# A change to a kernel

A Trainium2 kernel in Tile. Each change is traced through the code before it is run; then its result is given, and at the end why.

## The inputs

From the reference program:

~~~python
kernel_name = 'mk_adj_preln_d4_adj_512_44c83b'
~~~

The reference program's inputs, by name, type and shape:

~~~text
x: float32 [3327, 512]
adj: int32 [3327, 3327]
L0_gnn_W: float32 [512, 512]
L0_gnn_a_src: float32 [8, 64]
L0_gnn_a_dst: float32 [8, 64]
L1_gnn_W: float32 [512, 512]
L1_gnn_a_l: float32 [4, 128]
L1_gnn_a_r: float32 [4, 128]
L2_gnn_W: float32 [512, 512]
L2_gnn_attn: float32 [1024, 1]
L3_gnn_W: float32 [8, 512, 64]
L3_gnn_a: float32 [8, 128]
~~~

## The kernel

This version passes the check below. Parts that the changes do not touch are left out, as marked.

~~~python
import itertools
from contextlib import ExitStack
import concourse.bass as bass
import concourse.tile as tile
from concourse import mybir
from concourse.ap import dram_disjoint_views
from concourse.masks import make_identity
from concourse._compat import with_exitstack
F32 = mybir.dt.float32
U8 = mybir.dt.uint8
BF16 = mybir.dt.bfloat16
I32 = mybir.dt.int32
AF = mybir.ActivationFunctionType
OP = mybir.AluOpType
AX = mybir.AxisListType
P = 128
SLOPE = 0.2
EPS = 1e-5
TINY = 1e-37
HEADS = [8, 4, 1, 8]
SELF = [True, True, False, False]
ELU = [False, True, True, False]
BANK = 512
KMAX = 40
SEGS = 16
CAPS = [36, 25, 23, 22, 21, 21, 20, 20, 19, 19, 18, 18, 17, 17, 17, 16, 16, 15, 15, 15, 14, 14, 13, 13, 12, 11]
BOOST = 4096.0
# ... lines 28 to 34 stand in the diff
def tile_gat_dense(ctx: ExitStack, tc: tile.TileContext, x, adjT, ws, avs, out):
    nc = tc.nc
    N, F = adjT.shape[0], x.shape[1]
    NT = (N + P - 1) // P
    KC = F // P
    NL = len(HEADS)
    HF = F // 2
    def rows(t):
        return min(P, N - t * P)
    def width(blks):
        return len(blks) * P
    def split(n):
        cuts = [(NT * i + n - 1) // n for i in range(n + 1)]
        return [list(range(a, b)) for a, b in zip(cuts, cuts[1:])]
    EARLY = 1
    CHUNKS = [split(2), split(2), split(6), split(2)]
    WMAX = max(len(b) for c in CHUNKS for b in c) * P
    const = ctx.enter_context(tc.tile_pool(name="const", bufs=1))
    wpool = ctx.enter_context(tc.tile_pool(name="wpool", bufs=1))
    vpool = ctx.enter_context(tc.tile_pool(name="vpool", bufs=NT + EARLY))
    cpool = ctx.enter_context(tc.tile_pool(name="cpool", bufs=2))
    xpool = ctx.enter_context(tc.tile_pool(name="xpool", bufs=15))
    apool = ctx.enter_context(tc.tile_pool(name="apool", bufs=3))
    mpool = ctx.enter_context(tc.tile_pool(name="mpool", bufs=4))
    epool = ctx.enter_context(tc.tile_pool(name="epool", bufs=3))
    work = ctx.enter_context(tc.tile_pool(name="work", bufs=2))
    small = ctx.enter_context(tc.tile_pool(name="small", bufs=4))
    dram = ctx.enter_context(tc.tile_pool(name="dram", bufs=1, space=bass.MemoryType.DRAM))
    ps_o = ctx.enter_context(tc.tile_pool(name="ps_o", bufs=5, space=bass.MemoryType.PSUM))
    ps_t = ctx.enter_context(tc.tile_pool(name="ps_t", bufs=1, space=bass.MemoryType.PSUM))
    ps_v = ctx.enter_context(tc.tile_pool(name="ps_v", bufs=1, space=bass.MemoryType.PSUM))
    ident = const.tile([P, P], F32, name="ident")
    make_identity(nc, ident)
# ... lines 68 to 71 left out
    loops_d = [dram.tile([rows(t), NT * P], U8, name=f"loops_{t}") for t in range(NT)]
    plain_d = [dram.tile([rows(t), NT * P], U8, name=f"plain_{t}") for t in range(NT)]
    x_d = [[x[t * P:t * P + rows(t), :] for t in range(NT)]]
    for l in range(1, NL):
        x_d.append([dram.tile([rows(t), F], F32, name=f"x_{l}_{t}") for t in range(NT)])
    x_d.append([out[t * P:t * P + rows(t), :] for t in range(NT)])
    def first_mask(t, blks):
        p, c0, wd = rows(t), blks[0] * P, width(blks)
        a = epool.tile([P, WMAX], I32, name="a", tag="e")
        real = min(N - c0, wd)
        nc.sync.dma_start(a[:p, :real], adjT[t * P:t * P + p, c0:c0 + real])
        m = mpool.tile([P, WMAX], U8, name="m")
        nc.vector.tensor_scalar(m[:p, :real], a[:p, :real], 0.0, None, OP.is_gt)
        if real < wd:
            nc.gpsimd.memset(m[:p, real:wd], 1)
# ... lines 87 to 107 left out
    class Layer:
        def __init__(self, l):
            self.l, self.H, self.D = l, HEADS[l], F // HEADS[l]
            H, D = self.H, self.D
            self.DV = D + 1 if H > 1 else D
            self.w = wpool.tile([P, KC, 2, HF + 8], F32, name="w")
            for s in range(2):
                nc.scalar.dma_start(self.w[:, :, s, :HF],
                                    ws[l][:, s * HF:(s + 1) * HF].rearrange("(k p) n -> p k n", p=P))
            for s in range(2):
                av = work.tile([P, F], F32, name="av", tag="xn")
                nc.scalar.dma_start(av, bass.AP(tensor=avs[l].tensor, offset=avs[l].offset + s * F,
                                                ap=[[0, P], [1, F]]))
                for k in range(KC):
                    prod = work.tile([P, F], F32, name="prod", tag="y")
                    nc.vector.tensor_mul(prod.rearrange("p (s n) -> p s n", s=2),
                                         self.w[:, k, :, :HF],
                                         av.rearrange("p (s n) -> p s n", s=2))
                    nc.vector.tensor_reduce(self.w[:, k, s, HF:HF + H],
                                            prod.rearrange("p (h d) -> p h d", d=D), AX.X, OP.add)
            self.ab = cpool.tile([P, NT, 2, 8], F32, name="ab")
            nc.gpsimd.memset(self.ab, 0.0)
            self.c = cpool.tile([P, NT, 8], F32, name="c")
            self.hs = cpool.tile([P, NT, KC], F32, name="hs")
            self.aT = dram.tile([NT * H, P], F32, name=f"aT_{l}")
            self.vs = [None] * NT
        def project(self, t, xt):
            l, H, D, p = self.l, self.H, self.D, rows(t)
# ... lines 136 to 139 left out
            ve = small.tile([P, 1], F32, name="ve")
# ... lines 141 to 146 left out
            for k in range(KC):
                nc.tensor.transpose(pt[:, k, :p], xn[:p, k * P:(k + 1) * P], ident[:p, :p])
            hT = work.tile([P, KC, P], F32, name="hT")
            nc.scalar.activation(hT[:, :, :p], pt[:, :, :p], AF.Relu)
            if not SELF[l]:
                nc.vector.tensor_reduce(self.hs[:, t, :], hT[:, :, :p], AX.X, OP.add)
            pv = ps_v.tile([P, 2, BANK], F32, name="pv")
# ... lines 154 to 157 left out
            nc.scalar.activation(self.c[:p, t, :H], pv[:p, 1, HF:HF + H], AF.Exp, scale=SLOPE)
            nc.scalar.activation(self.ab[:p, t, :, :H], pv[:p, :, HF:HF + H], AF.Exp, scale=1.0 - SLOPE)
            v = vpool.tile([P, 9 * 65], F32, name="v")
            if H == 1:
                nc.vector.tensor_scalar(v[:p, :F].rearrange("p (s n) -> p s n", s=2), pv[:p, :, :HF],
                                        self.c[:p, t, 0:1], None, OP.mult)
            else:
                vh = v[:p, :H * (D + 1)].rearrange("p (h d) -> p h d", h=H)
                nc.vector.tensor_tensor(
                    vh[:, :, :D].rearrange("p (s h) d -> p s h d", s=2),
                    pv[:p, :, :HF].rearrange("p s (h d) -> p s h d", d=D),
                    self.c[:p, t, :H].rearrange("p (s h) -> p s h", s=2).unsqueeze(3)
                    .to_broadcast([p, 2, H // 2, D]), OP.mult)
                nc.gpsimd.tensor_copy(vh[:, :, D], self.c[:p, t, :H])
                if H == 8:
                    nc.gpsimd.memset(v[:, H * (D + 1):], 0.0)
            self.vs[t] = v
        def targets(self, tiles):
            H = self.H
            n = len(tiles) * H
            flat = work.tile([P, P], F32, name="flat")
            nc.gpsimd.tensor_copy(flat[:, :n].rearrange("p (t h) -> p t h", h=H),
                                  self.ab[:, tiles[0]:tiles[-1] + 1, 0, :H])
            pt = ps_t.tile([P, KC, P], F32, name="pt")
            nc.tensor.transpose(pt[:n, 0, :], flat[:, :n], ident)
            aTs = work.tile([P, P], F32, name="aTs")
            nc.vector.tensor_copy(aTs[:n], pt[:n, 0, :])
            nc.sync.dma_start(self.aT[tiles[0] * H:tiles[0] * H + n, :], aTs[:n])
        def target_row(self, h, blks):
            a = apool.tile([P, WMAX], F32, name="arow")
            src = bass.AP(tensor=self.aT.tensor, offset=self.aT.offset + (blks[0] * self.H + h) * P,
                          ap=[[0, P], [self.H * P, len(blks)], [1, P]])
            nc.sync.dma_start(a[:, :len(blks) * P].rearrange("p (t n) -> p t n", n=P), src)
            return a
        def mean(self):
            hm = small.tile([P, KC], F32, name="hm")
            nc.vector.tensor_reduce(hm, self.hs.rearrange("p t k -> p k t"), AX.X, OP.add)
            nc.vector.tensor_scalar(hm, hm, 1.0 / N, None, OP.mult)
            pv = ps_v.tile([P, 2, BANK], F32, name="pv")
            for s in range(2):
                for k in range(KC):
                    nc.tensor.matmul(pv[:, s, :HF], hm[:, k:k + 1].to_broadcast([P, P]),
                                     self.w[:, k, s, :HF], start=(k == 0), stop=(k == KC - 1))
# ... lines 201 to 209 stand in the diff
        th = work.tile([P, F], F32, name="th", bufs=1)
        nc.scalar.activation(th[:r, :wd], neg[:r, :wd], AF.Tanh, scale=0.5)
        nc.scalar.activation(neg[:r, :wd], neg[:r, :wd], AF.Exp)
        nc.vector.scalar_tensor_tensor(th[:r, :wd], neg[:r, :wd], 1.0, th[:r, :wd], OP.add, OP.mult)
        nc.vector.scalar_tensor_tensor(y[:r, :wd], y[:r, :wd], 0.0, th[:r, :wd], OP.max, OP.add)
    def attend(L, blks, heads, per_bank, xs, us, mean, first):
        l, H, D, DV = L.l, L.H, L.D, L.DV
        wd = width(blks)
        arows = [L.target_row(h, blks) for h in heads]
        every = [(h, b) for h in heads for b in blks]
        slots = [every[i:i + per_bank] for i in range(0, len(every), per_bank)]
        po = [ps_o.tile([P, BANK], F32, name="po") for _ in slots]
        where = {hb: (o, i * DV) for o, s in zip(po, slots) for i, hb in enumerate(s)}
        acc = None
        if H == 1:
            acc = work.tile([P, 5 * P], F32, name="acc", bufs=1)
            nc.gpsimd.memset(acc[:, :wd], 0.0)
        for t in range(NT):
            p = rows(t)
            m = first_mask(t, blks) if first else load_mask(l, t, blks)
            for h, arow in zip(heads, arows):
                e = epool.tile([P, WMAX], F32, name="e")
                nc.scalar.activation(e[:p, :wd], arow[:p, :wd], AF.Relu, bias=-1.0,
                                     scale=L.ab[:p, t, 1, h:h + 1])
                nc.vector.scalar_tensor_tensor(e[:p, :wd], e[:p, :wd], 1.0, m[:p, :wd], OP.add, OP.mult)
                if acc is not None:
                    nc.vector.scalar_tensor_tensor(acc[:p, :wd], e[:p, :wd], L.c[:p, t, h:h + 1],
                                                   acc[:p, :wd], OP.mult, OP.add)
                for b in blks:
                    o, o0 = where[h, b]
                    e0 = (b - blks[0]) * P
                    dst, mov = o[:, o0:o0 + DV], L.vs[t][:p, h * DV:(h + 1) * DV]
                    if H == 8:
                        dst = twice(dst, per_bank * DV - o0)
                        mov = twice(mov, (H - h) * DV)
                    nc.tensor.matmul(dst, e[:p, e0:e0 + P], mov,
                                     start=(t == 0 and o0 == 0), stop=(t == NT - 1),
                                     skip_group_check=True)
        den1 = None
        if acc is not None:
            den1 = ps_v.tile([P, 2, BANK], F32, name="pv")
            for i, b in enumerate(blks):
                nc.tensor.matmul(den1[:, 0, i:i + 1], acc[:, i * P:(i + 1) * P], ones, start=(i == 0),
                                 stop=True, skip_group_check=True)
        for o, slot in zip(po, slots):
            n = len(slot)
            if den1 is not None:
                i0 = slot[0][1] - blks[0]
                den = den1[:, 0, i0:i0 + n]
            else:
                den = o[:, :n * DV].rearrange("p (b d) -> p b d", d=DV)[:, :, D]
# ... lines 261 to 263 left out
            else:
                for i, (h, b) in enumerate(slot):
                    if h == 0:
                        nc.vector.tensor_scalar(us[b][:rows(b)], den[:rows(b), i:i + 1], 0.0, None, OP.is_equal)
                nc.vector.tensor_scalar_max(rden[:, :n], den, TINY)
                nc.vector.reciprocal(rden[:, :n], rden[:, :n])
            for i, (h, b) in enumerate(slot):
                r = rows(b)
                xc = xs[b][:r, h * D:(h + 1) * D]
                num = o[:r, i * DV:i * DV + D]
                if ELU[l]:
                    y = work.tile([P, F], F32, name="y")
                    nc.vector.tensor_scalar(y[:r, :D], num, rden[:r, i:i + 1], None, OP.mult)
                    if not SELF[l]:
                        nc.vector.scalar_tensor_tensor(y[:r, :D], mean[:r, h * D:(h + 1) * D], us[b][:r],
                                                       y[:r, :D], OP.mult, OP.add)
                    elu(y, r, D)
                    nc.vector.tensor_add(xc, xc, y[:r, :D])
                else:
                    nc.vector.scalar_tensor_tensor(xc, num, rden[:r, i:i + 1], xc, OP.mult, OP.add)
# ... lines 284 to 287 left out
    L = Layer(0)
    for tiles in CHUNKS[0]:
        for t in tiles:
            L.project(t, load_x(0, t))
        L.targets(tiles)
    for l in range(NL):
        H = L.H
        nxt = Layer(l + 1) if l + 1 < NL else None
        mean = None if SELF[l] else L.mean()
        group = 2 if H == 8 else 1
        per_bank = BANK // L.DV - (1 if H == 8 else 0)
        late = []
        for ci, blks in enumerate(CHUNKS[l]):
            xs = {b: load_x(l, b) for b in blks}
            us = {b: small.tile([P, 1], F32, name="u", bufs=NT) for b in blks} if not SELF[l] else {}
            for h0 in range(0, H, group):
                attend(L, blks, range(h0, h0 + group), per_bank, xs, us, mean, l == 0 and h0 == 0)
            for b in blks:
                r = rows(b)
                if not SELF[l] and not ELU[l]:
                    nc.vector.scalar_tensor_tensor(xs[b][:r], mean[:r], us[b][:r], xs[b][:r], OP.mult, OP.add)
                nc.scalar.dma_start(x_d[l + 1][b], xs[b][:r])
                if nxt is not None and (b < EARLY or b in CHUNKS[l][-1]):
                    nxt.project(b, xs[b])
            if nxt is not None and (blks[-1] < EARLY or blks is CHUNKS[l][-1]):
                nxt.targets(blks)
            elif nxt is not None:
                late.append(blks)
        for blks in late:
            for b in blks:
                if b >= EARLY:
# ... lines 319 to 324 stand in the diff
        HF, KC = F // 2, F // P
        self.l, self.H, self.D = l, HEADS[l], F // HEADS[l]
        self.nc, self.work, self.HF = nc, work, HF
        self.w = pool.tile([P, KC, 2, HF + 8], F32, name="w")
        self.av = pool.tile([P, 2, F], F32, name="av", bufs=1)
        for s in range(2):
            nc.sync.dma_start(self.w[:, :, s, :HF],
                              ws[l][:, s * HF:(s + 1) * HF].rearrange("(k p) n -> p k n", p=P))
            nc.sync.dma_start(self.av[:, s, :], bass.AP(tensor=avs[l].tensor, offset=avs[l].offset + s * F,
                                                        ap=[[0, P], [1, F]]))
        if self.H < 8:
            nc.vector.memset(self.w[:, :, :, HF + self.H:], 0.0)
        self.left = [(s, k) for s in range(2) for k in range(KC)]
    def fold(self):
        if not self.left:
            return
        nc, HF = self.nc, self.HF
        s, k = self.left.pop(0)
        prod = self.work.tile([P, 2 * HF], F32, name="prod", bufs=1)
        nc.vector.tensor_mul(prod.rearrange("p (s n) -> p s n", s=2), self.w[:, k, :, :HF],
                             self.av[:, s, :].rearrange("p (s n) -> p s n", s=2))
        nc.vector.tensor_reduce(self.w[:, k, s, HF:HF + self.H],
                                prod.rearrange("p (h d) -> p h d", d=self.D), AX.X, OP.add)
def centred(nc, xt, small, work):
# ... lines 349 to 352 left out
    xn = work.tile([P, xt.shape[1]], F32, name="xn")
    nc.vector.tensor_scalar(xn, xt, mv[:, 0:1], None, OP.subtract)
    ve = small.tile([P, 1], F32, name="ve")
    nc.vector.tensor_scalar_add(ve, mv[:, 1:2], EPS)
    return xn, ve
def rooted(nc, ve, small, half=None):
    rstd = small.tile([P, 1], F32, name="rstd")
    if half is not None:
        nc.gpsimd.tensor_tensor(rstd, ve, half, OP.pow)
        return rstd
    hv = small.tile([P, 1], F32, name="hv")
    nc.vector.tensor_scalar(hv, ve, -0.5, None, OP.mult)
    nc.vector.tensor_scalar(rstd.bitcast(I32), ve.bitcast(I32), -0.5, float(0x5F3759DF), OP.mult, OP.add)
    for _ in range(3):
        q = small.tile([P, 1], F32, name="q")
        nc.vector.tensor_scalar(q, rstd, rstd, hv, OP.mult, OP.mult)
        r2 = small.tile([P, 1], F32, name="rstd")
        nc.vector.tensor_scalar(r2, q, 1.5, rstd, OP.add, OP.mult)
        rstd = r2
    return rstd
def turned(nc, xn, ident, ps_t):
    KC = xn.shape[1] // P
    pt = ps_t.tile([P, KC, P], F32, name="pt")
# ... lines 376 to 395 left out
def centred_by_scalar(nc, xt, small, work):
    F = xt.shape[1]
    waste = work.tile([P, F], F32, name="waste", bufs=1)
    sums = small.tile([P, 1], F32, name="sums")
    nc.scalar.activation(waste, xt, AF.Copy, accum_out=sums)
# ... lines 401 to 403 left out
    nc.scalar.activation(xn, xt, AF.Identity, bias=nm)
# ... lines 405 to 407 left out
    ve = small.tile([P, 1], F32, name="ve")
    nc.vector.tensor_scalar(ve, squares, 1.0 / F, EPS, OP.mult, OP.add)
    return xn, ve
class Slots:
    class Part:
        def __init__(self, pool, name, blocks):
            self.blocks, c = [], 0
            for t0, t1 in blocks:
                k = CAPS[t0]
                self.blocks.append((t0, t1, k, c))
                c += (t1 - t0) * k
            self.columns = c
            self.idx = pool.tile([P, c], I32, name="idx" + name)
            self.twice = pool.tile([P, c], I32, name="twice" + name)
    def __init__(self, pool, NT):
        self.parts = [self.Part(pool, "a", [(18, NT)]), self.Part(pool, "b", [(1, 18), (0, 1)])]
    def __call__(self, t, k, twice=False):
# ... lines 425 to 430 left out
def tile_gat_stack(ctx: ExitStack, tc: tile.TileContext, x, adj, adjT, ws, avs, out):
    nc = tc.nc
    NP, F = x.shape
    N = adjT.shape[0]
    NT = NP // P
    SEG = NP // SEGS
    BINS = KMAX + 1
    const = ctx.enter_context(tc.tile_pool(name="const", bufs=1))
    dram = ctx.enter_context(tc.tile_pool(name="dram", bufs=1, space=bass.MemoryType.DRAM))
    tabx = dram.tile([NP + 1, 2 * ROW], F32, name="tabx")
    tabs = [dram.tile([NP + 1, ROW], F32, name=f"tab{i}") for i in range(2)]
    ident = const.tile([P, P], F32, name="ident")
    make_identity(nc, ident)
    half = const.tile([P, 1], F32, name="half")
# ... lines 445 to 447 left out
    late = ctx.enter_context(tc.tile_pool(name="late", bufs=1))
    L = late.tile([P, NT, KMAX], F32, name="L")
    low = late.tile([P, NT, P], F32, name="low")
    with ExitStack() as c1:
        once = c1.enter_context(tc.tile_pool(name="once", bufs=1))
        wpool = c1.enter_context(tc.tile_pool(name="w0", bufs=1))
        apool = c1.enter_context(tc.tile_pool(name="adj", bufs=3))
        kpool = c1.enter_context(tc.tile_pool(name="key", bufs=3))
        work = c1.enter_context(tc.tile_pool(name="work0", bufs=2))
        small = c1.enter_context(tc.tile_pool(name="small0", bufs=4))
        ps_t = c1.enter_context(tc.tile_pool(name="ps_t0", bufs=1, space=bass.MemoryType.PSUM))
        ps_v = c1.enter_context(tc.tile_pool(name="ps_v0", bufs=1, space=bass.MemoryType.PSUM))
        ps_n = c1.enter_context(tc.tile_pool(name="ps_n", bufs=2, space=bass.MemoryType.PSUM))
        ps_k = c1.enter_context(tc.tile_pool(name="ps_k", bufs=1, space=bass.MemoryType.PSUM))
# ... lines 462 to 470 left out
        def counting(n, step, base, channel):
            whole = once.tile([P, n], I32, name=f"whole{n}")
            nc.gpsimd.iota(whole, [[step, n]], base=base, channel_multiplier=channel)
            real = once.tile([P, n], F32, name=f"real{n}")
# ... lines 475 to 480 left out
        nc.scalar.activation(boost, ident, AF.Copy, scale=BOOST)
# ... lines 482 to 494 left out
        part = once.tile([P, NT], F32, name="part")
# ... lines 496 to 500 left out
        W = Weights(nc, wpool, work, 0, ws, avs)
        while W.left:
            W.fold()
        for t in range(NT):
# ... lines 505 to 544 left out
            xn, ve = centred_by_scalar(nc, xt, small, work)
            pv = projected(nc, W, cut(nc, turned(nc, xn, ident, ps_t), work), ps_v)
            rstd = rooted(nc, ve, small, half)
            nc.scalar.activation(vx[:, :ROW].rearrange("p (s n) -> p s n", s=2), pv[:, :, :ROW // 2], AF.Copy,
                                 scale=rstd)
            nc.sync.dma_start(tabx[t * P:(t + 1) * P, :], vx)
        with tc.manual_schedule(engines={mybir.EngineType.Pool, mybir.EngineType.PE,
# ... lines 552 to 566 left out
            nc.vector.tensor_reduce(wrong[:, 0:1], m1, AX.X, OP.add)
            m1 = small.tile([P, NT], F32, name="m1", bufs=2)
            nc.vector.tensor_tensor(m1, own, L[:, :, 0], OP.not_equal)
            nc.vector.tensor_reduce(wrong[:, 1:2], m1, AX.X, OP.add)
            junk = small.tile([P, BINS], F32, name="junk")
            nc.vector.tensor_tensor(junk, base[:, :BINS], limit, OP.is_gt)
            nc.vector.tensor_reduce(wrong[:, 2:3], junk, AX.X, OP.add)
            pn = ps_n.tile([P, BANK], F32, name="pn", bufs=1)
# ... lines 575 to 578 left out
            for i, part_ in enumerate(slots.parts):
                t0, t1 = min(b[0] for b in part_.blocks), max(b[1] for b in part_.blocks)
                high = fixed[:, 304:512] if i == 0 else ps_k.tile([P, BANK], F32, name="high")
                high = high[:, :NT * (t1 - t0)].rearrange("p (t h) -> p t h", h=t1 - t0)
                nc.vector.tensor_tensor(high, ahead[:, t0:t1].unsqueeze(1).to_broadcast([P, NT, t1 - t0]),
                                        hi.unsqueeze(2).to_broadcast([P, NT, t1 - t0]), OP.is_equal)
                n = part_.columns
                if i == 0:
                    (_, _, k, _), = part_.blocks
                    every = once.tile([P, NT, n], F32, name="every")
                    nc.vector.tensor_tensor(every.rearrange("p t (h k) -> p t h k", k=k),
                                            L[:, :, :k].unsqueeze(2).to_broadcast([P, NT, t1 - t0, k]),
                                            high.unsqueeze(3).to_broadcast([P, NT, t1 - t0, k]), OP.mult)
                pi = ps_i.tile([P, BANK], F32, name="pi")
                for t in range(NT):
                    if i == 0:
                        rhs = every[:, t, :]
                        nc.vector.tensor_scalar(low[:, t, :], ahead, lo[:, t:t + 1], None, OP.is_equal)
                    else:
                        rhs = late.tile([P, n], F32, name="rhs", bufs=2)
                        for b0, b1, k, c in part_.blocks:
                            nc.vector.tensor_tensor(
                                rhs[:, c:c + (b1 - b0) * k].rearrange("p (t k) -> p t k", k=k),
                                L[:, t, :k].unsqueeze(1).to_broadcast([P, b1 - b0, k]),
                                high[:, t, b0 - t0:b1 - t0].unsqueeze(2).to_broadcast([P, b1 - b0, k]), OP.mult)
                    nc.tensor.matmul(pi[:, :n], low[:, t, :], rhs, start=(t == 0), stop=(t == NT - 1))
                nc.scalar.activation(part_.idx, pi[:, :n], AF.Copy)
                nc.scalar.activation(part_.twice, pi[:, :n], AF.Copy, scale=2.0)
    with tc.If(nc.values_load(bad[0:1, 0:1]) > 0) as cond:
        tile_gat_dense(tc, x[:N, :], adjT, ws, avs, out)
    with cond.Else():
        tile_gat_lists(tc, x, adj, ws, avs, out, ident, half, slots, low, tabx, tabs)
@with_exitstack
def tile_gat_lists(ctx: ExitStack, tc: tile.TileContext, x, adj, ws, avs, out, ident, half, slots, low, tabx, tabs):
    nc = tc.nc
    NP, F = x.shape
    NT = NP // P
# ... lines 616 to 628 stand in the diff
    wide = 3 * P
    masks = [dram.tile([NT, P, wide], U8, name=f"mask{p}") for p in range(ND // 3)]
    ident_b = spool.tile([P, P], BF16, name="ident_b", bufs=1)
    nc.scalar.activation(ident_b, ident, AF.Copy)
    one = spool.tile([P, 1], F32, name="one", bufs=1)
    nc.vector.memset(one, 1.0)
    odd = spool.tile([P, ND], I32, name="odd", bufs=1)
    low = low.rearrange("p t n -> p (t n)")
    def gather(out_, table, which):
        nc.gpsimd.indirect_dma_start(out=out_, out_offset=None, in_=table,
                                     in_offset=bass.IndirectOffsetOnAxis(ap=which, axis=0))
    waiting = []
    def scatter():
        while waiting:
            dst, t, rows = waiting.pop(0)
            nc.gpsimd.indirect_dma_start(out=dst, out_offset=bass.IndirectOffsetOnAxis(ap=slots(t, 0), axis=0),
                                         in_=rows, in_offset=None)
    class Tile:
        def __init__(self, l, t, W):
            self.l, self.t, self.W = l, t, W
            first = GROUP - 1 if l == 0 else GROUP
            self.k0 = [0] + list(range(first, CAPS[t], GROUP))
            self.own = first - 1 if l == 0 else 0
            self.groups = []
        def fetch(self):
# ... lines 654 to 657 left out
            g = gpool.tile([P, GROUP, ROW], F32, name="g")
            for q in range(n):
                if l > 0 and k0 + q == 0:
                    nc.sync.dma_start(g[:, 0, :], own_d[l % 2][t])
                elif l > 0:
                    gather(g[:, q, :], tabs[l % 2], slots(t, k0 + q))
                elif k0 + q == self.own:
                    gather(g[:, q:q + 2, :].rearrange("p q n -> p (q n)"), tabx, slots(t, 0))
                else:
                    gather(g[:, q, :], tabx.rearrange("r (s n) -> (r s) n", s=2),
                           slots(t, k0 + q + (k0 == 0), twice=True))
            self.groups.append((k0, n, g))
        def scored(self, i):
            H = HEADS[self.l]
            k0, n, g = self.groups[i]
            if i == 0:
                if H > 1:
                    self.po, pw = [pools["o"].tile([P, BANK], F32, name="bank") for _ in range(2)]
                else:
                    self.acc = pools["o"].tile([P, BANK], F32, name="bank")
# ... lines 678 to 688 left out
        def group(self, i):
            H, K, wt = HEADS[self.l], CAPS[self.t], self.wt
            D = F // H
# ... lines 692 to 711 left out
        def divisors(self):
            H, K = HEADS[self.l], CAPS[self.t]
            den = self.den = small.tile([P, 8], F32, name="den")
# ... lines 715 to 717 left out
        def means(self):
            H, den = HEADS[self.l], self.den
            if H == 1:
                self.y = next(ys)
                nc.vector.tensor_scalar(self.y, self.acc, den[:, 0:1], None, OP.mult)
                return
            self.y = self.po
            y = self.y.rearrange("p (h d) -> p h d", h=H)
            nc.vector.tensor_tensor(y, y, den[:, :H].unsqueeze(2).to_broadcast([P, H, F // H]), OP.mult)
# ... lines 727 to 751 left out
        def root(self):
            if self.W is not None:
                ve = small.tile([P, 1], F32, name="ve")
# ... lines 755 to 770 left out
        def ends(self, s):
            b = s + 1 if ELU[self.l] else s
            for d, place, piece in [(s + 1, "scored", self.bent), (b, "last", self.added),
                                    (b + 1, "scored", self.centre), (b + 1, "last", self.root),
                                    (b + 2, "first", self.turn), (b + 3, "scored", self.cut),
                                    (b + 3, "last", self.project), (b + 5, "scored", self.rows),
                                    (b + 5, "last", scatter)]:
                later(d, place, piece)
# ... lines 779 to 783 left out
    class Mask:
        def __init__(self, t, side):
            self.t, self.side, self.k0 = t, side, [0]
# ... lines 787 to 794 left out
        def scored(self, i):
# ... lines 796 to 820 left out
    class Whole(Tile):
        def means(self):
            self.y = low[:, self.t % 3 * F:(self.t % 3 + 1) * F]
            nc.vector.tensor_scalar(self.y, self.po, self.den, None, OP.mult)
    class Wholes:
        def __init__(self, l, W):
            self.l, self.tiles = l, [Whole(l, t, W) for t in range(ND)]
            self.s = pools["e"].tile([P, ND], F32, name="s", bufs=1)
            for t in range(ND):
                nc.sync.dma_start(self.s[:, t:t + 1], own_d[l % 2][t][:, F // 2:F // 2 + 1])
            self.b, self.c, self.mc = [pools["e"].tile([P, NT], F32, name=n, bufs=1) for n in ("b", "c", "mc")]
            self.a = [low[:, 5 * F + p % 2 * wide:5 * F + (p % 2 + 1) * wide] for p in range(ND // 3)]
            self.v, self.e, self.mk, self.r = {}, {}, {}, {}
        def targets(self, p):
            pa = pools["t"].tile([P, F // P, P], F32, name="pt")
            for q in range(3):
                nc.tensor.matmul(pa[:, q, :], self.s[:, 3 * p + q:3 * p + q + 1].to_broadcast([P, P]), ident,
                                 start=True, stop=True)
            nc.scalar.activation(self.a[p], pa[:, :3, :], AF.Exp, scale=1.0 - SLOPE)
        def load(self, p, j):
            v = self.v[p, j] = pools["e"].tile([P, ROW], F32, name="ve", bufs=4)
            nc.sync.dma_start(v, tabs[self.l % 2][j * P:(j + 1) * P, :])
            mk = self.mk[p, j] = pools["e"].tile([P, wide], U8, name="mk", bufs=3)
            nc.sync.dma_start(mk, masks[p][j])
        def weights(self, p, j):
            if p == ND // 3:
                return
            b, c, mc = [t[:, j:j + 1] for t in (self.b, self.c, self.mc)]
            if p == 0:
                d = self.v[p, j][:, ROW - 8:ROW - 7]
                nc.scalar.activation(b, d, AF.Exp)
                nc.scalar.activation(c, d, AF.Exp, scale=SLOPE)
                nc.scalar.activation(mc, c, AF.Copy, scale=-1.0)
            r = self.r[p, j] = pools["o"].tile([P, wide], F32, name="r")
            nc.scalar.activation(r, self.a[p], AF.Relu, scale=b, bias=mc)
        def masked(self, p, j):
            i = j % SUMS
            if i == 0:
                four = pools["e"].tile([P, 1 + SUMS, wide], F32, name="em", bufs=2)
                if j > 0:
                    self.added(four[:, 0, :], self.four[:, j == SUMS:, :])
                self.four = four
            self.e[p, j] = self.four[:, 1 + i, :]
            nc.vector.scalar_tensor_tensor(self.e[p, j], self.r.pop((p, j)), self.c[:, j:j + 1],
                                           self.mk.pop((p, j)), OP.add, OP.mult)
            if j == NT - 1:
                self.added(self.a[p], self.four[:, :i + 2, :])
        def added(self, out_, parts):
            nc.vector.tensor_reduce(out_, parts.rearrange("p j c -> p c j"), AX.X, OP.add)
        def products(self, p, j):
            e, v = self.e.pop((p, j)), self.v.pop((p, j))
            for q in range(3):
                tl = self.tiles[3 * p + q]
                if j == 0:
                    tl.po = pools["w"].tile([P, BANK], F32, name="whole")
                nc.tensor.matmul(tl.po.rearrange("p (s m) -> p s m", s=2), e[:, q * P:(q + 1) * P],
                                 v.rearrange("p (s m) -> p s m", s=2)[:, :, :F // 2],
                                 start=(j == 0), stop=(j == NT - 1))
        def divisors(self, p):
            self.pd = pools["t"].tile([P, F // P, P], F32, name="pt")
            for q in range(3):
                nc.tensor.matmul(self.pd[:, 0, q:q + 1], self.a[p][:, q * P:(q + 1) * P], one, start=True, stop=True)
        def means(self, p):
            den = small.tile([P, 3], F32, name="den3")
            nc.vector.reciprocal(den, self.pd[:, 0, :3])
            for q in range(3):
                tl = self.tiles[3 * p + q]
                tl.den = den[:, q:q + 1]
                tl.means()
        def place(self, n):
            per = n // (ND // 3)
            for p in range(ND // 3):
                s0 = p * per
                later(s0 - 4 if p else -1, "first", lambda p=p: self.targets(p))
                for j in range(NT):
                    s = s0 + j * (per - 2) // NT
                    later(max(s - 3, -1), "first", lambda p=p, j=j: self.load(p, j))
                    if (p, j) == (0, 0):
                        later(-1, "scored", lambda: self.weights(0, 0))
                    later(s, "first", lambda p=p, j=j: (self.masked(p, j), self.weights(*divmod(p * NT + j + 1, NT))))
                    later(s + 1, "first", lambda p=p, j=j: self.products(p, j))
                later(s + 1, "first", lambda p=p: self.divisors(p))
# ... lines 903 to 908 stand in the diff
    out_v = dram_disjoint_views(out, NT)
    ctx.enter_context(tc.manual_schedule(engines={mybir.EngineType.Pool, mybir.EngineType.PE,
                                                  mybir.EngineType.DVE, mybir.EngineType.Activation}))
    order = list(reversed(range(NT)))
    ys = itertools.cycle([low[:, 3 * F:4 * F], low[:, 4 * F:5 * F]])
    W = None
# ... lines 915 to 937 stand in the diff
            for s in range(-1, at_end):
                def do(place):
                    for piece in at.pop((s, place), []):
                        piece()
                while fetched < min(len(steps), s + LOOK):
                    steps[fetched][0].fetch()
                    fetched += 1
                do("first")
                if s + 1 < len(steps):
                    steps[s + 1][0].scored(steps[s + 1][1])
                do("scored")
                if 0 <= s < len(steps):
                    tl, i = steps[s]
                    tl.group(i)
                    if i == len(tl.k0) - 1:
                        tl.finish(s)
                do("last")
                if s == 16 and l + 2 < NL:
                    following = Weights(nc, wpool, work, l + 2, ws, avs)
                if l == 0 and s in (0, 1, 2):
                    for _ in range(3):
                        W.fold()
# ... lines 960 to 963 left out
def kernel(x, adj, L0_gnn_W, L0_gnn_a_src, L0_gnn_a_dst, L1_gnn_W, L1_gnn_a_l, L1_gnn_a_r, L2_gnn_W,
# ... lines 965 to 972 left out
    F, d3 = W0.shape[1], W3.shape[2]
    N = np.asarray(x).shape[0]
# ... lines 975 to 1000 left out
~~~

## The check

Each version is built for the chip and then run in the instruction-level simulator with its race detector on. The run must end, and the outputs must be finite and agree with the reference within bounds. A version can fail by a data race, a semaphore race, a deadlock, NaN or inf, wrong values, a read of memory that it has not written, or a refusal by the build. The simulator fills memory that was never written with NaN and refuses most reads of bytes that still belong to an earlier tile. Tile gives a tile its slot at its first write; tiles of one tag take their slots in the order in which the code first writes them, while other ready work may be reordered; a deadlock over slots is found when the kernel is built.

## Change 1, to the kernel above

~~~diff
--- before.py
+++ after.py
@@ -28,7 +28,8 @@
 FAR = -30000.0
 ROW = 528
 GROUP = 4
-ND = 9
+DENSE = [0, 0, 9, 2]
+ND = max(DENSE)
 SUMS = 4
 ROUND = 1.5 * 2.0 ** 23
 @with_exitstack
@@ -201,9 +202,6 @@
             mean = cpool.tile([P, F], F32, name="mean", bufs=1)
             nc.vector.tensor_copy(mean.rearrange("p (s n) -> p s n", s=2), pv[:, :, :HF])
             return mean
-    def twice(ap, gap):
-        return bass.AP(tensor=ap.tensor, offset=ap.offset,
-                       ap=[list(ap.ap[0]), [gap, 2], list(ap.ap[-1])])
     def elu(y, r, wd):
         neg = work.tile([P, F], F32, name="neg", bufs=1)
         nc.vector.tensor_scalar_min(neg[:r, :wd], y[:r, :wd], 0.0)
@@ -319,6 +317,9 @@
                     nxt.project(b, load_x(l + 1, b))
             nxt.targets(blks)
         L = nxt
+def twice(ap, gap):
+    return bass.AP(tensor=ap.tensor, offset=ap.offset,
+                   ap=[list(ap.ap[0]), [gap, 2], list(ap.ap[-1])])
 class Weights:
     def __init__(self, nc, pool, work, l, ws, avs):
         F = ws[l].shape[0]
@@ -616,13 +617,14 @@
     NL = len(HEADS)
     LOOK = 7
     xpool = ctx.enter_context(tc.tile_pool(name="xpool", bufs=1))
-    wpool = ctx.enter_context(tc.tile_pool(name="wpool", bufs=2))
     gpool = ctx.enter_context(tc.tile_pool(name="gpool", bufs=LOOK))
     spool = ctx.enter_context(tc.tile_pool(name="spool", bufs=2))
-    work = ctx.enter_context(tc.tile_pool(name="work", bufs=2))
     small = ctx.enter_context(tc.tile_pool(name="small", bufs=4))
     dram = ctx.enter_context(tc.tile_pool(name="dram", bufs=1, space=bass.MemoryType.DRAM))
-    ps_v = ctx.enter_context(tc.tile_pool(name="ps_v", bufs=1, space=bass.MemoryType.PSUM))
+    before = ctx.enter_context(ExitStack())
+    wpool = before.enter_context(tc.tile_pool(name="wpool", bufs=2))
+    work = before.enter_context(tc.tile_pool(name="work", bufs=2))
+    ps_v = before.enter_context(tc.tile_pool(name="ps_v", bufs=1, space=bass.MemoryType.PSUM))
     xs = [xpool.tile([P, F], F32, name=f"x{t}") for t in range(NT)]
     own_d = [[dram.tile([P, ROW], F32, name=f"own{i}_{t}") for t in range(NT)] for i in range(2)]
     tabs_v = [dram_disjoint_views(t[:, :], NT) for t in tabs]
@@ -903,6 +905,112 @@
                 later(s + 2, "last", lambda p=p: self.means(p))
                 for q in range(3):
                     self.tiles[3 * p + q].ends(s + 2 + q)
+    class Several:
+        def __init__(self, l, n, W):
+            self.l, self.n, self.H, self.D = l, n, HEADS[l], F // HEADS[l]
+            self.tiles = [Tile(l, t, W) for t in range(n)]
+            self.s = pools["e"].tile([P, n, 8], F32, name="s", bufs=1)
+            for t in range(n):
+                nc.sync.dma_start(self.s[:, t, :self.H], own_d[l % 2][t][:, F // 2:F // 2 + self.H])
+            self.a = low[:, 2 * F:2 * F + self.H * n * P].rearrange("p (h c) -> p h c", h=self.H)
+            H, DV = self.H, self.D + 1
+            self.vs = [pools["e"].tile([P, (H + 1) * DV], F32, name=f"vs{i}", bufs=1) for i in range(2)]
+            for vs in self.vs:
+                nc.scalar.activation(vs[:, H * DV:], ident[:, :DV], AF.Copy, scale=0.0)
+            every = list(itertools.product(range(n), range(H)))
+            self.per = BANK // DV - (H == 8)
+            self.po = [pools["w"].tile([P, BANK], F32, name="whole") for _ in range(0, n * H, self.per)]
+            self.where = {qh: (self.po[i // self.per], i % self.per * DV) for i, qh in enumerate(every)}
+            self.v, self.mk, self.k, self.r, self.e = {}, {}, {}, {}, {}
+        def targets(self, q, half):
+            pa = pools["k"].tile([P, BANK], F32, name="k").rearrange("p (h c) -> p h c", c=P)
+            for h in range(4):
+                nc.tensor.matmul(pa[:, h, :], self.s[:, q, 4 * half + h:4 * half + h + 1].to_broadcast([P, P]), ident,
+                                 start=True, stop=True)
+            nc.scalar.activation(self.a[:, 4 * half:4 * half + 4, q * P:(q + 1) * P], pa, AF.Exp, scale=1.0 - SLOPE)
+        def zeros(self):
+            zero = self.vs[0][:, self.H * (self.D + 1):self.H * (self.D + 1) + 1].to_broadcast([P, BANK])
+            for o in self.po:
+                nc.tensor.matmul(o, ident, zero, start=True, stop=False, skip_group_check=True)
+        def load(self, j):
+            v = self.v[j] = pools["e"].tile([P, ROW], F32, name="ve", bufs=2)
+            nc.sync.dma_start(v, tabs[self.l % 2][j * P:(j + 1) * P, :])
+            mk = self.mk[j] = pools["e"].tile([P, self.n * P], U8, name="mk", bufs=2)
+            nc.sync.dma_start(mk, masks[0][j, :, :self.n * P])
+        def factors(self, j):
+            n, H = self.n * P, self.H
+            real = pools["e"].tile([P, n], BF16, name="real", bufs=2)
+            nc.scalar.activation(real, self.mk.pop(j), AF.Copy)
+            k = self.k[j] = pools["k"].tile([P, BANK], F32, name="k")
+            nc.tensor.matmul(k[:, :n], ident_b, real, start=True, stop=True)
+            d = self.v[j][:, ROW - 8:ROW - 8 + H]
+            nc.scalar.activation(k[:, n:n + H], d, AF.Exp, scale=SLOPE)
+            vs = self.vs[j % 2].rearrange("p (h d) -> p h d", d=self.D + 1)[:, :H, self.D]
+            nc.scalar.activation(vs, d, AF.Exp, scale=SLOPE)
+            self.b = pools["e"].tile([P, 8], F32, name="b", bufs=2)
+            nc.scalar.activation(self.b[:, :H], d, AF.Exp, scale=1.0 - SLOPE)
+        def weights(self, j, half):
+            r = self.r[j, half] = pools["e"].tile([P, 4, self.n * P], F32, name="r", bufs=2)
+            for h in range(4):
+                g = 4 * half + h
+                nc.scalar.activation(r[:, h, :], self.a[:, g, :], AF.Relu, bias=-1.0, scale=self.b[:, g:g + 1])
+        def features(self, j):
+            H, D, n = self.H, self.D, self.n * P
+            v = self.v.pop(j).rearrange("p (s m) -> p s m", s=2)[:, :, :F // 2]
+            nc.vector.tensor_tensor(
+                self.vs[j % 2][:, :H * (D + 1)].rearrange("p (s h d) -> p s h d", s=2, d=D + 1)[:, :, :, :D],
+                v.rearrange("p s (h d) -> p s h d", d=D),
+                self.k[j][:, n:n + H].rearrange("p (s h) -> p s h", s=2).unsqueeze(3).to_broadcast([P, 2, H // 2, D]),
+                OP.mult)
+        def masked(self, j, half):
+            n = self.n * P
+            e = self.e[j, half] = pools["e"].tile([P, 4, n], F32, name="em", bufs=3)
+            nc.vector.scalar_tensor_tensor(e, self.r.pop((j, half)), 1.0,
+                                           self.k[j][:, :n].unsqueeze(1).to_broadcast([P, 4, n]), OP.add, OP.mult)
+        def products(self, j, half):
+            H, DV = self.H, self.D + 1
+            e, vs = self.e.pop((j, half)), self.vs[j % 2]
+            for q in range(self.n):
+                for h in range(4 * half, 4 * half + 4):
+                    o, o0 = self.where[q, h]
+                    dst, mov = o[:, o0:o0 + DV], vs[:, h * DV:(h + 1) * DV]
+                    if H == 8:
+                        dst, mov = twice(dst, self.per * DV - o0), twice(mov, (H - h) * DV)
+                    nc.tensor.matmul(dst, e[:, h - 4 * half, q * P:(q + 1) * P], mov, start=False,
+                                     stop=(j == NT - 1), skip_group_check=True)
+        def means(self, q):
+            H, DV, tl = self.H, self.D + 1, self.tiles[q]
+            tl.y = low[:, q * F:(q + 1) * F]
+            h = 0
+            while h < H:
+                o, o0 = self.where[q, h]
+                n = min(H - h, self.per - o0 // DV)
+                part = o[:, o0:o0 + n * DV].rearrange("p (h d) -> p h d", d=DV)
+                den = small.tile([P, 8], F32, name="den")
+                nc.vector.reciprocal(den[:, :n], part[:, :, self.D])
+                nc.vector.tensor_tensor(tl.y[:, h * self.D:(h + n) * self.D].rearrange("p (h d) -> p h d", d=self.D),
+                                        part[:, :, :self.D], den[:, :n].unsqueeze(2).to_broadcast([P, n, self.D]),
+                                        OP.mult)
+                h += n
+        def place(self, n):
+            halves = range(self.H // 4)
+            for q in range(self.n):
+                for half in halves:
+                    later(-1, "first", lambda q=q, half=half: self.targets(q, half))
+            later(-1, "first", self.zeros)
+            for j in range(NT):
+                s = j * n // NT
+                later(max(s - 4, -1), "first", lambda j=j: self.load(j))
+                later(s, "scored", lambda j=j: self.factors(j))
+                later(s + 1, "first", lambda j=j: self.features(j))
+                for half in halves:
+                    later(s + half, "scored", lambda j=j, half=half: self.weights(j, half))
+                    later(s + half + 1, "first", lambda j=j, half=half: self.masked(j, half))
+                    later(s + half + 2, "first", lambda j=j, half=half: self.products(j, half))
+            s += len(halves) + 2
+            for q in range(self.n):
+                later(s, "last", lambda q=q: self.means(q))
+                self.tiles[q].ends(s + q)
     at = {}
     def later(s, place, piece):
         at.setdefault((s, place), []).append(piece)
@@ -915,23 +1023,30 @@
     following = Weights(nc, wpool, work, 1, ws, avs)
     for l in range(NL):
         W, following = following, None
+        if l == NL - 1:
+            before.close()
         with ExitStack() as c2:
             def pool(name, bufs, **kw):
                 return c2.enter_context(tc.tile_pool(name=f"{name}{l}", bufs=bufs, **kw))
             psum = dict(space=bass.MemoryType.PSUM)
             whole = HEADS[l] == 1
-            pools = {"o": pool("ps_o", 1 if whole else 4, **psum), "t": pool("ps_t", 1 if whole else 2, **psum)}
+            pools = {"o": pool("ps_o", 1 if whole else 4, **psum)}
+            if l < NL - 1:
+                pools.update(t=pool("ps_t", 1 if whole else 2, **psum))
             if whole:
                 pools.update(w=pool("ps_w", 3, **psum), e=pool("epool", 1))
                 wholes = Wholes(l, W)
             else:
                 pools.update(m=pool("mpool", 3))
-            tiles = [Tile(l, t, W) for t in order if not whole or t >= ND]
+                if DENSE[l]:
+                    pools.update(w=pool("ps_w", 3, **psum), k=pool("ps_k", 1, **psum), e=pool("epool", 1))
+                    wholes = Several(l, DENSE[l], W)
+            tiles = [Tile(l, t, W) for t in order if t >= DENSE[l]]
             steps = [(tl, i) for tl in tiles for i in range(len(tl.k0))]
             if l == 0:
                 for i, (t, side) in enumerate(itertools.product(range(ND), range(2))):
                     steps.insert(12 + 7 * i, (Mask(t, side), 0))
-            if whole:
+            if DENSE[l]:
                 wholes.place(len(steps) - 6)
             at_end = len(steps) + 12
             fetched = 0
~~~

### Trace

1. The diff by hunk.
- Hunk 1: `DENSE = [0, 0, 9, 2]`, `ND = max(DENSE)` = 9, the old value.
- Hunks 2 and 3: `twice` moves from inside `tile_gat_dense` to module level, text unchanged.
- Hunk 4: `wpool`, `work`, `ps_v` (PSUM) move into a new ExitStack `before`, opened after `dram`.
- Hunk 5: class `Several`. It touches `low`, SBUF tags s, vs0, vs1, ve, mk, real, b, r, em, PSUM tags whole and k, `masks[0]`, `tabs`, `own_d`.
- Hunk 6: `before.close()` at l = 3; no `ps_t` pool at l = 3; pools ps_w (3), ps_k (1), epool; tiles 0 and 1 leave the list path at l = 3.

2. Numbers at l = 3. F = 512, H = 8, D = 64, DV = 65, n = 2, `n * P` = 256. `CAPS` has 26 entries, so NT = 26 is taken. `per` = 512 // 65 − 1 = 6. `range(0, 16, 6)` gives three po tiles, matching `bufs` 3. PSUM banks: o 4 + w 3 + k 1 = 8, with `ps_v` closed. That is the full count of 8 and fits.

3. Is `before.close()` in stack order? At l = 3 the pools of the previous `c2` are closed, and `before` holds the last pools opened. `following = Weights(...)` is made under `l + 2 < NL`, so the last one is made at l = 1 and W is None at l = 3. `root` shows the guard `if self.W is not None`. The bodies of `bent`, `added`, `centre`, `turn`, `cut`, `project`, `rows` are left out, so their use of `work` or `pools["t"]` at l = 3 cannot be read.

4. `low` ranges. `self.a` = columns 1024 to 1024 + 8·256 = 3072, within 26·128 = 3328. `tl.y` = 0:512 and 512:1024, disjoint from it. `ys` covers 1536:2560 and overlaps, but `next(ys)` stands under `if H == 1`, and H = 8 here. `targets` writes all of `a` for q = 0, 1 and half = 0, 1 at step −1, before `weights(0, 0)` at step 0. `a[:, g, c]` holds exp(0.8·s) of target column c, from `s.to_broadcast` transposed against `ident`; four single matmuls with `start=True` each overwrite their own columns.

5. Accumulators. `zeros` writes all 512 columns of each po with `start=True`, with zeros taken from `vs[0]` column 520, which `__init__` wrote as `ident[:, :65]` times 0.0. The Trainium skill, PSUM — Partial Sum Buffer, states that such a matmul sets the written-bits of the columns it writes, so every later `start=False` product adds. `where`: i = 0..5 in bank 0, 6..11 in bank 1, 12..15 in bank 2, o0 = 0..325. `twice(dst, 390 − o0)` puts the second block at 390:455, inside 512. `twice(mov, (8 − h)·65)` puts the second block at 520:585, the zero block; `vs` has 9·65 = 585 columns. The step stays along the partition. `means(0)`: h = 0, n = 6; h = 6, bank 1, o0 = 0, n = 2. `means(1)`: h = 0, i = 8, o0 = 130, n = 4; h = 4, bank 2, n = 4. All 16 slots are read once.

6. Spacing of j. Steps for t = 2..25 are ceil(CAPS/4): 6,6,6,6,5,5,5,5,5,5,5,5,5,4,4,4,4,4,4,4,4,4,3,3 = 24 + 45 + 36 + 6 = 111. `place(105)`, s = j·105 // 26: 0, 4, 8, 12, ..., j = 13 at 52, j = 25 at 100. Gaps are 4 or 5. Final s = 104, `ends` reaches 105 + 5 = 110 < `at_end` 123.

7. Slot rotation. For block j: factors at s scored; weights half 0 at s, half 1 at s+1; features and masked 0 at s+1; masked 1 and products 0 at s+2; products 1 at s+3. The single k slot is last read at s+2, and the next `factors` writes it at s+4, so no slot cycle arises. `self.b` is replaced at s+4, after its use at s+1. `ve` and `mk` (bufs 2): load(0) at −1, load(1) at 0, load(j+2) at s(j+2) − 4 ≥ s(j) + 4, after the reads at s(j) and s(j)+1. `vs[j % 2]` is rewritten 8 steps later. `r` (2) and `em` (3) take two tiles per block and are free by s+3. Nothing waits on a later instruction.

8. Written before read in k. The matmul writes `k[:, :256]`, the ScalarE activation writes `k[:, 256:264]` in fp32, a 4-byte dtype, legal for PSUM. `features` reads 256:264, `masked` reads 0:256. Each VectorE instruction has one PSUM input and one SBUF input. The TensorE write, ScalarE write and VectorE reads share one bank but one tile, so Tile orders them. `masks[0][j, :, :256]` covers target tiles 0 and 1, written by `Mask` at l = 0 with ND unchanged. `d` = columns 520:528 of the table row, as `Wholes` reads at `ROW - 8`.

9. Arithmetic. (relu(a·b − 1) + 1)·mask = max(a·b, 1)·mask, times `vs` scaled by exp(0.2·d), with column D holding exp(0.2·d) for the denominator. This is exp(leaky) up to a per-target factor, which cancels. The reciprocal has no floor; a target with an empty mask row would give inf, and whether such graphs reach this branch is decided in left-out lines that `Wholes.means` also relies on.

10. Immediate operands of the new activations. `scale=0.0`, `SLOPE`, `1.0 - SLOPE` are scale immediates. `bias=-1.0` with `AF.Relu` is a float bias. The same operand stands in `attend`, but that call lies in `tile_gat_dense`, inside the `tc.If` branch, after its left-out lines 68 to 71; the new call lies in the `Else` branch. The list path so far passes only tiles as bias: `bias=mc`, `bias=nm`. The Trainium skill, ScalarE: Activation LUTs, states that a bias is either an immediate or a per-partition pointer operand, so the operand is legal for the engine. If it were backed by a constant tile written only in the `If` branch, the `Else` branch would read unwritten bytes; how the builder lowers it, the Trainium skill does not say.

11. SBUF space at l = 3. Added bytes per partition: s 64, vs 4680, ve 4224, mk 512, real 1024, b 64, r 8192, em 12288 = 31048. Freed: w 2·4·2·264·4 = 16896, av 4096, prod 2048 = 23040, plus the other `work` tags, which are left out. The total cannot be formed; the visible growth is at most about 8 KiB over the old layer 3.

12. Weighing. Banks, slots, indices and written-bits close on printed lines. The riskiest new access is the `start=False` accumulation into shared banks, closed by `nc.tensor.matmul(o, ident, zero, start=True, ...)` in `zeros`. Open points are the float bias in the `Else` branch, the unseen `Tile` pieces after `before.close()`, and SBUF space; none shows a certain fault. The forecast is a pass.

Verdict before the run: it passes the check (chance of passing: 62 in 100).

### Result

The version passed the check. It also gave the right result on a Trainium2 chip.

## Why change 1 passed

A near version read memory that it had not written, or went out of bounds:

~~~text
RuntimeError: Attempt to read data for psum tensor whole_42809 (id: 891) accessed memory that's potentially conflicting with
  - whole_41571 (line 877, id: 835)
~~~

From that version to this one:

~~~diff
--- before.py
+++ after.py
@@ -917,5 +917,5 @@
             self.vs = [pools["e"].tile([P, (H + 1) * DV], F32, name=f"vs{i}", bufs=1) for i in range(2)]
             for vs in self.vs:
-                nc.vector.memset(vs[:, H * DV:], 0.0)
+                nc.scalar.activation(vs[:, H * DV:], ident[:, :DV], AF.Copy, scale=0.0)
             every = list(itertools.product(range(n), range(H)))
             self.per = BANK // DV - (H == 8)
@@ -929,4 +929,8 @@
                                  start=True, stop=True)
             nc.scalar.activation(self.a[:, 4 * half:4 * half + 4, q * P:(q + 1) * P], pa, AF.Exp, scale=1.0 - SLOPE)
+        def zeros(self):
+            zero = self.vs[0][:, self.H * (self.D + 1):self.H * (self.D + 1) + 1].to_broadcast([P, BANK])
+            for o in self.po:
+                nc.tensor.matmul(o, ident, zero, start=True, stop=False, skip_group_check=True)
         def load(self, j):
             v = self.v[j] = pools["e"].tile([P, ROW], F32, name="ve", bufs=2)
@@ -973,5 +977,5 @@
                     if H == 8:
                         dst, mov = twice(dst, self.per * DV - o0), twice(mov, (H - h) * DV)
-                    nc.tensor.matmul(dst, e[:, h - 4 * half, q * P:(q + 1) * P], mov, start=(j == 0 and o0 == 0),
+                    nc.tensor.matmul(dst, e[:, h - 4 * half, q * P:(q + 1) * P], mov, start=False,
                                      stop=(j == NT - 1), skip_group_check=True)
         def means(self, q):
@@ -994,4 +998,5 @@
                 for half in halves:
                     later(-1, "first", lambda q=q, half=half: self.targets(q, half))
+            later(-1, "first", self.zeros)
             for j in range(NT):
                 s = j * n // NT
~~~

The weak place is the 16 sums packed six to a bank. `where` uses i = 8q + h and bank i // 6, but `products` issues by half. At j = 0, half 0 writes i = 0..3, then i = 8..11 (bank 1, o0 = 130..325). Bank 1's o0 = 0 slot, i = 6, comes only in half 1.

The near version had `start=(j == 0 and o0 == 0)`, so bank 1's first matmul lacked start. The Trainium skill, PSUM — Partial Sum Buffer, states that such a matmul adds where the written-bit is set and that the bits belong to the physical bank. It therefore read old contents: the message names `whole_42809` against `whole_41571`, whose line 877 is `tl.po = pools["w"].tile([P, BANK], F32, name="whole")`, a layer-2 accumulator of `Wholes.products`; bank 1 is the only one of the three banks whose first matmul lacked start. By the same rule the late start at i = 6 would clear the bits of i = 8..11 and lose their j = 0 terms (not run).

`zeros` closes both faults. `nc.tensor.matmul(o, ident, zero, start=True, ...)` writes all 512 columns of each bank at step −1, and every product has `start=False`. In `attend` the `o0 == 0` test is safe because issue order follows `every`, so o0 = 0 is first in each bank.

The trace in hindsight. Step 5 decided it by closing the accumulation on `zeros`. It did not work out the issue order by half, under which `start=(j == 0 and o0 == 0)` fails.

Step 6, "Gaps are 4 or 5", is false: j·105 // 26 = 4j for j ≤ 25, so every gap is 4. Step 7 holds with 4.

Step 10, "The list path so far passes only tiles as bias: `bias=mc`, `bias=nm`", is unsupported: `bias=nm` is in `centred_by_scalar`, whose printed call is in `tile_gat_stack`, and "only" rests on left-out lines.

Steps 3, 8 (the layout of `masks[0]`) and 9 rested on left-out lines. The build settles SBUF space and `before.close()`; the results settle the float bias and the unfloored reciprocal for these inputs.

To carry over. When several accumulation groups share a PSUM bank and the loop issues them in another order than the slot table, list the first matmul issued into each bank. Where the groups are open at once in one quadrant, check that it alone carries start, or that none of them carries start behind a whole-bank zero matmul with start (or, on trn2, a VectorE memset to 0).
